# A change to a kernel

A Trainium2 kernel in raw Bass. Each change is traced through the code before it is run; then its result is given, and at the end why.

## The kernel

This version passes the check below. Parts that the changes do not touch are left out, as marked.

~~~python
from contextlib import ExitStack
import concourse.bass as bass
import concourse.mybir as mybir
import numpy as np
F32 = mybir.dt.float32
F32R = mybir.dt.float32r
ALU = mybir.AluOpType
ACT = mybir.ActivationFunctionType
AX = mybir.AxisListType
P = 128
D = 512
NF = D // P
HEADS, HD = 16, 32
GROUPS = HEADS // 4
DFF = 2048
NM = DFF // P
TOK = 512
NB = TOK // P
SUP = 1024
CH = 32
NC = SUP // CH
NU = GROUPS * NC
TC = TOK // CH
TU = GROUPS * TC
K2, V2, Q2, P2, B2 = range(5)
# ... lines 26 to 32 stand in the diff
    j = (p % CH)[:, None]
# ... lines 34 to 42 stand in the diff
PROJ = [("b", 0)] + [(k, g4) for g4 in range(GROUPS) for k in ("v", "q", "k")]
PROJ_AT = {kg: j for j, kg in enumerate(PROJ)}
# ... lines 45 to 48 left out
def solver_slots(systems):
    slots = [[] for _ in range(2 * NC * systems)]
    turn = 1200
    for s in range(1, systems):
        steps = [("turn", n, turn) for n in range(GROUPS)]
        for j in range(1, CH - 1):
            w = 3 * (CH - 1 - j) * j + 64
            steps += [("mul", j, w), ("add", j, w)]
        steps += [("back", n, turn) for n in range(GROUPS)]
        begin, end = max(0, 2 * (NC * (s - 1) - 8)), 2 * (NC * s - 8)
        share = sum(w for _, _, w in steps) / (end - begin - 1)
        credit, at = 0, 0
        for half in range(begin, end):
# ... lines 62 to 71 stand in the diff
    NBLK = T // P
    x_v = a["L0_attn_x"].rearrange("a (t b p) d -> (a t) p b d", b=NB, p=P)
    out_v = out.rearrange("a (t b p) d -> (a t) p b d", b=NB, p=P)
    x1_v = x1_d.rearrange("(t b p) d -> t p b d", b=NB, p=P)
    z_v = z_d.rearrange("(t b p) d -> t p b d", b=NB, p=P)
# ... lines 77 to 87 left out
    def heads(b):
        return b.rearrange("p h j -> p (h j)")
    with ExitStack() as top:
        def sems(names):
            return [top.enter_context(nc.semaphore(n)) for n in names.split()]
        def sbuf(stack, name, shape, dt=F32):
            return stack.enter_context(nc.sbuf_tensor(name, shape, dt))
        bank = [top.enter_context(nc.psum_tensor(f"bank{i}", [P, 512], F32)) for i in range(8)]
        cst = sbuf(top, "cst", [P, C_END])
        win = sbuf(top, "win", [P, NF, P])
        wout = sbuf(top, "wout", [P, D])
        w1t = sbuf(top, "w1t", [P, 8])
        b1t = sbuf(top, "b1t", [P, 8])
        w2t = sbuf(top, "w2t", [P, 8])
        bint = sbuf(top, "bint", [P, 1])
        b2t = sbuf(top, "b2t", [P, 1])
        boutb = sbuf(top, "boutb", [P, D])
# ... lines 105 to 113 stand in the diff
        d_x, d_x1, (p_win, p_wout) = sems("d_x0 d_x1"), sems("d_s0 d_s1"), sems("p_win p_wout")
        d_stage = sems(" ".join(f"d_stage{i}" for i in range(8)))
        STAGED2 = 32
        STAGED3 = [48] * 4 + [16] * 4
        with ExitStack() as st:
            kb2 = [sbuf(st, f"kb{i}", [P, TC, GROUPS, CH]) for i in range(2)]
            vb = sbuf(st, "vb", [P, TC, GROUPS, CH])
            qk = sbuf(st, "qk", [P, 2, TC, GROUPS, CH])
            pb = sbuf(st, "pb", [P, TC, GROUPS, CH])
            rawk = sbuf(st, "rawk", [P, TC, GROUPS, CH])
            kbuf = sbuf(st, "kbuf", [P, TC, GROUPS, CH])
            ltb = sbuf(st, "ltb", [P, TC, GROUPS, CH])
            sq = sbuf(st, "sq", [P, TC, CH])
# ... lines 127 to 133 stand in the diff
            wbeta = rawk[:, 0:4, :, :].rearrange("p k g c -> p k (g c)")
            wp["b"] = sbuf(st, "wb_hi", [P, NF, P], F32R), sbuf(st, "wb_lo", [P, NF, P], F32R)
# ... lines 136 to 158 stand in the diff
        v_bn0, v_ag0, v_nm0, v_xb, v_g, v_x1, v_bn1, v_ag1, v_nm1, v_ri, v_h, v_lo = sems(
            "v_bn0 v_ag0 v_nm0 v_xb v_g v_x1 v_bn1 v_ag1 v_nm1 v_ri v_h v_lo")
        v_bs, v_V, v_K, v_nrm, v_rn, v_kn, v_KT, v_kbT, v_lt, v_P, v_wbc, v_wb, v_wlo = sems(
            "v_bs v_V v_K v_nrm v_rn v_kn v_KT v_kbT v_lt v_P v_wbc v_wb v_wlo")
        o_z, o_rs0, o_rs1, o_ri, o_bg, o_pow, o_kb = sems("o_z o_rs0 o_rs1 o_ri o_bg o_pow o_kb")
        def product(e, o, lhs, rhs, first, last):
# ... lines 165 to 167 left out
        def sp_project(e):
# ... lines 169 to 181 left out
            def store_v(t):
                e.wait_ge(v_V, 4 * t + 4)
                e.dma_start(slot(t, V2), chunked(vb[:, :, :, :])).then_inc(d_v, 16)
# ... lines 185 to 187 left out
            def store_k(t):
                e.wait_ge(v_kn, 4 * t + 4)
                e.dma_start(slot(t, K2), chunked(kb2[t % 2][:, :, :, :])).then_inc(d_k, 16)
# ... lines 191 to 193 left out
            def store_gram(t):
                e.wait_ge(v_lt, 16 * t + 16)
                e.dma_start(lt_d[t // 2, :, (t % 2) * TC:(t % 2 + 1) * TC, :, :], ltb[:, :, :, :]).then_inc(d_lts, 16)
                e.wait_ge(v_P, 16 * t + 16)
                e.dma_start(slot(t, P2), chunked(pb[:, :, :, :])).then_inc(d_p, 16)
            def load_weights(i):
                j = i % 8
# ... lines 201 to 206 stand in the diff
            e.dma_start(wbraw[:, :, :], a["L0_attn_wbeta"].rearrange("(k p) h -> p k h", p=P)).then_inc(d_w1, 16)
            for h in range(4):
                e.dma_start(bbeta[32 * h:32 * h + GROUPS, :],
# ... lines 210 to 217 left out
            for i in range(8, 12):
                load_weights(i)
# ... lines 220 to 230 stand in the diff
                store_q(t)
            store_k(NT - 1)
            store_b(NT - 1)
            store_gram(NT - 1)
        def pe_project(e):
# ... lines 236 to 255 left out
            def hidden(t):
                e.wait_ge(a_xT, 4 * t + 4)
                bank_free(WIN_BANK)
                for f in range(NF):
                    m = e.matmul(bank[WIN_BANK][:, :], win[:, f, :], xT1[:, f, :], start=f == 0, stop=f == NF - 1)
                m.then_inc(p_win, 1)
                released[WIN_BANK] = a_relu, 8 * t + 8
            def ffn_out(t):
                e.wait_ge(v_g, 8 * t + 8)
# ... lines 265 to 271 stand in the diff
                kind, g4 = PROJ[j]
                bk, c = (13 * t + j) % 3, slice(g4 * P, (g4 + 1) * P)
# ... lines 274 to 276 left out
                elif t == 0 and g4 == 0:
# ... lines 278 to 337 left out
        def act_project(e):
# ... lines 339 to 351 left out
                             scale=rs_x1[:, NB * t + b:NB * t + b + 1]).then_inc(a_y1, 1)
            def x_turned(t, f):
# ... lines 354 to 359 stand in the diff
                if f == 0:
                    if t:
# ... lines 362 to 364 left out
                e.activation(hT1[0][:, f, :], bank[H_BANK[f]][:, :], ACT.Copy,
                             scale=ln1[:, f:f + 1]).then_inc(a_hi, 1)
            def relus(t, *hs):
                for h in hs:
                    if h == 0:
                        e.wait_ge(p_win, t + 1)
# ... lines 371 to 418 left out
            def split(i):
                e.wait_ge(d_stage[i % 8], 16 * (i // 8 + 1))
                e.activation(pieces1[i][1], stage1[i % 8], ACT.Copy).then_inc(a_whi, 1)
# ... lines 422 to 511 left out
        def dve_project(e):
# ... lines 513 to 522 left out
            def shift0(t):
                e.wait_ge(o_rs0, 2 * t + 2)
                e.scalar_tensor_tensor(nm1[:, :], mv1[0][:, :, 0], -1.0, rs1[:, :],
                                       ALU.mult, ALU.mult).then_inc(v_nm0, 1)
            def add_bout(t, b):
                i = t % 2
                e.wait_ge(a_y0, 4 * t + b + 1)
                if t == 0 and b == 0:
# ... lines 531 to 547 stand in the diff
                    e.wait_ge(p_wout, 4 * t + b + 1)
                    e.wait_ge(v_xb, 4 * t + b + 1)
                    e.tensor_tensor(X[t % 2][:, b, :], bank[6 + b % 2][:, :], X[t % 2][:, b, :],
                                    ALU.add).then_inc(v_x1, 1)
# ... lines 552 to 561 left out
            def shift1(t):
                u = slice(NB * t, NB * t + NB)
                e.wait_ge(o_rs1, 2 * t + 2)
                e.scalar_tensor_tensor(nm_x1[:, u], mv1[1][:, :, 0], -1.0, rs_x1[:, u],
                                       ALU.mult, ALU.mult).then_inc(v_nm1, 1)
                e.tensor_tensor(ri[:, :], rs_x1[:, u], rs_x1[:, u], ALU.mult).then_inc(v_ri, 1)
                e.wait_ge(v_ri, 3 * t + 1)
                e.tensor_tensor(ri[:, :], ri[:, :], mv1[1][:, :, 1], ALU.mult).then_inc(v_ri, 1)
                e.wait_ge(v_ri, 3 * t + 2)
                e.tensor_scalar(ri[:, :], ri[:, :], RMS_EPS, None, ALU.add).then_inc(v_ri, 1)
            def scale_h(t, b):
# ... lines 573 to 575 left out
                e.tensor_scalar(Y[t % 2][:, b, :], Y[t % 2][:, b, :], ri[:, b:b + 1], None,
                                ALU.mult).then_inc(v_h, 1)
            def h_low(t, f):
                e.wait_ge(a_hi, 4 * t + f + 1)
                e.scalar_tensor_tensor(hT1[1][:, f, :], bank[H_BANK[f]][:, :], ln1[:, f:f + 1], hT1[0][:, f, :],
                                       ALU.mult, ALU.subtract).then_inc(v_lo, 1)
            def turn_beta(t):
# ... lines 583 to 585 left out
                e.transpose(flat(bs[:, :, :]), proj[(13 * t) % 2][:, :]).then_inc(v_bs, 1)
            def turn_v(t, g4):
# ... lines 588 to 591 left out
                e.transpose(vb[:, :, g4, :], blocks(proj[n % 2][:, :])).then_inc(v_V, 1)
# ... lines 593 to 598 left out
            def norms(t, g4):
                e.wait_ge(a_sq, 4 * t + g4 + 1)
                e.tensor_reduce(nrm[:, g4 * TC:(g4 + 1) * TC], sq[:, :, :], AX.X, ALU.add).then_inc(v_nrm, 1)
            def scale_k(t, g4):
                u, n = slice(g4 * TC, (g4 + 1) * TC), 4 * t + g4
                K = kb2[t % 2][:, :, g4, :]
# ... lines 605 to 613 stand in the diff
                e.transpose(qk[:, 1, :, g4, :], K).then_inc(v_KT, 1)
            def turn_kb(t, g4):
                e.wait_ge(o_kb, 4 * t + g4 + 1)
                e.transpose(rawk[:, :, g4, :], kbuf[:, :, g4, :]).then_inc(v_kbT, 1)
            def mask(t, n):
                g4, c = n // 4, slice(4 * (n % 4), 4 * (n % 4) + 4)
                gb = bank[6 + n % 2][:, 0:4 * WIDE].rearrange("p (u s i) -> p u s i", s=2, i=CH)
                e.wait_ge(p_gram, 16 * t + n + 1)
                if t:
                    e.wait_ge(d_lts, 16 * t)
                    e.wait_ge(d_p, 16 * t)
                e.tensor_tensor(ltb[:, c, g4, :], gb[:, :, 1, :], gmask[:, 0:1, :].broadcast_to([P, 4, CH]),
# ... lines 626 to 631 stand in the diff
            e.wait_ge(d_par, PAR)
            e.scalar_tensor_tensor(b1t[:, :], w1t[:, :], bint[:, 0:1], b1t[:, :],
                                   ALU.mult, ALU.add).then_inc(v_fold, 1)
# ... lines 635 to 642 left out
            for h in range(4):
                e.tensor_copy(wbeta[:, :, 32 * h:32 * h + GROUPS], wbraw[:, :, h:HEADS:4]).then_inc(v_wbc, 1)
            e.wait_ge(a_wb, 1)
            e.tensor_tensor(wp["b"][1][:, :, :], wbeta, wp["b"][0][:, :, :], ALU.subtract).then_inc(v_wb, 1)
# ... lines 647 to 682 left out
            for t in range(NT):
# ... lines 684 to 704 left out
                if t + 2 < NT:
                    shift0(t + 2)
# ... lines 707 to 712 stand in the diff
                    mask(t - 1, 5)
                turn_v(t, 1)
# ... lines 715 to 781 left out
        def pool_project(e):
# ... lines 783 to 789 left out
            def deviation1(t):
                u = slice(NB * t, NB * t + NB)
                e.wait_ge(v_ag1, t + 1)
                e.tensor_scalar(rs_x1[:, u], mv1[1][:, :, 1], LN_EPS, None, ALU.add).then_inc(o_rs1, 1)
# ... lines 794 to 798 left out
            def betas(t):
# ... lines 800 to 802 left out
                e.tensor_copy(bg1[t % 2][:, :, :], bs[:, :, 0:GROUPS]).then_inc(o_bg, 1)
            def root(t, g4):
                e.wait_ge(v_nrm, 4 * t + g4 + 1)
                u = slice(g4 * TC, (g4 + 1) * TC)
                e.tensor_tensor(nrm[:, u], nrm[:, u], pos_half.broadcast_to([P, TC]), ALU.pow).then_inc(o_pow, 1)
            def beta_k(t, g4):
                e.wait_ge(v_kn, 4 * t + g4 + 1)
# ... lines 810 to 812 left out
                    e.wait_ge(v_kbT, 4 * (t - 1) + g4 + 1)
                else:
# ... lines 815 to 820 stand in the diff
            deviation0(0)
            deviation1(0)
            inverse(0)
            deviation0(1)
            for t in range(NT):
                betas(t)
# ... lines 827 to 836 stand in the diff
                    deviation1(t + 1)
                root(t, 1)
# ... lines 839 to 845 stand in the diff
        with ExitStack() as st:
            wo = sbuf(st, "wo_hi", [P, NF, D], F32R), sbuf(st, "wo_lo", [P, NF, D], F32R)
            bo = sbuf(st, "bo", [P, D])
            ringA = sbuf(st, "ringA", [P, 4, 3, P])
            ringB = sbuf(st, "ringB", [P, 4, 3, P])
            lt = sbuf(st, "lt", [P, NC, GROUPS, CH])
            xt = [sbuf(st, f"xt{i}", [P, NC, GROUPS, CH]) for i in range(2)]
            sysf = sbuf(st, "sysf", [P, GROUPS, CH * (CH + 1)])
            tmp = sbuf(st, "tmp", [P, GROUPS, 16 * 15])
            nR = [sbuf(st, f"nR{i}", [P, GROUPS, CH]) for i in range(2)]
            de = [sbuf(st, f"de{i}", [P, GROUPS, HD]) for i in range(2)]
            sT = [sbuf(st, f"sT{i}", [P, GROUPS, HD]) for i in range(2)]
            oh = sbuf(st, "oT_hi", [P, GROUPS, P], F32R), sbuf(st, "oT_lo", [P, GROUPS, P], F32R)
            x1b = [sbuf(st, f"x1b{i}", [P, D]) for i in range(2)]
            zb = [sbuf(st, f"zb{i}", [P, D]) for i in range(2)]
        stage2 = [b[:, :] for b in x1b + zb]
        RK, RV, RX = range(3)
        RQ, RP, RB = range(3)
        sysb = sysf[:, :, 0:CH * CH].rearrange("p n (i j) -> p n i j", i=CH)
        diagonal = sysf[:, :, :].rearrange("p n (i x) -> p n i x", x=CH + 1)[:, :, :, 0]
        SLOTS = solver_slots(NS)
        SOLVES = 2 * (CH - 2)
        B_WO, B_R, B_DELTA, B_STATE, B_OUT = 0, (1, 3), (4, 5), 6, (7, 2)
        d_bo, d_lt = sems("d_bo d_lt")
# ... lines 870 to 878 stand in the diff
        def pair_bank(q):
# ... lines 880 to 896 stand in the diff
                e.dma_start(ringB[:, c % 4, :, :], heads_d[c, :, Q2:B2 + 1, :]).then_inc(d_B[c % 4], 16)
            def load_x1(blk):
                i = blk % 2
# ... lines 900 to 931 stand in the diff
                    load_x1(blk + 1)
# ... lines 933 to 943 stand in the diff
            def tiles(out, lhsT, rhs, first):
                for n in range(GROUPS):
                    for h in range(4):
                        r = slice(32 * h, 32 * h + 32)
                        m = e.matmul(out[r, n, :], lhsT[r, n, :], rhs[r, n, :], start=first and n == 0, stop=True,
                                     skip_group_check=True)
                return m
            def split(b):
                return b.rearrange("p (n d) -> p n d", n=GROUPS)
            def place(j):
# ... lines 954 to 956 left out
            def values(j):
                tiles(place(j), split(ringA[:, j, RX, :]), split(ringA[:, j, RV, :]), j % 2 == 0)
            def keys(j):
                tiles(split(bank[B_R[j % 2]][:, 0:P]), split(ringA[:, j, RK, :]), split(ringA[:, j, RX, :]),
                      True).then_inc(p_R, 1)
            def ahead(j):
                values(j)
                keys(j)
            def delta(j):
# ... lines 966 to 973 stand in the diff
                for k in ks:
                    f, (x, y) = k // 3, ((0, 0), (0, 1), (1, 0))[k % 3]
                    m = e.matmul(bank[B_WO][:, :], oh[x][:, f, :], wo[y][:, f, :], start=k == 0, stop=k == 11)
# ... lines 977 to 1019 stand in the diff
                        e.reg_add(now, now, 1)
                        delta(j)
                        if j == 0:
                            e.wait_ge(d_B[0], slot_b)
                            e.wait_ge(v_olo, out)
                            e.reg_add(out, out, 4)
                        out_state(j)
                        if j == 0:
                            e.wait_ge(d_A[2], slot_a)
                            e.wait_ge(d_A[3], slot_a)
# ... lines 1030 to 1035 left out
                        elif j == 3:
                            e.wait_ge(d_A[0], next_a)
                            e.wait_ge(d_A[1], next_a)
                            e.reg_add(next_a, next_a, 32)
                            ahead(0)
                        e.wait_ge(a_delta, now)
                        if j < 3:
                            e.wait_ge(d_B[j + 1], slot_b)
# ... lines 1044 to 1050 left out
                        elif j == 1:
                            e.wait_ge(v_olo, out)
                            e.wait_ge(v_z, out)
                            e.reg_add(out, out, 4)
                            out_product(range(0, 4))
                        elif j == 2:
# ... lines 1057 to 1098 stand in the diff
                             ACT.Copy).then_inc(a_delta, 2)
            def state(c):
                e.wait_ge(p_state, c + 1)
# ... lines 1102 to 1109 stand in the diff
                e.wait_ge(d_x1b[i], 16 * (blk // 2 + 1))
                if blk >= 2:
# ... lines 1112 to 1132 stand in the diff
            normalize(NBLK - 1)
        def dve_delta(e):
            def turn(s, n):
                if n == 0:
                    e.wait_ge(d_lt, 16 * (s + 1))
                if s:
                    e.wait_ge(v_back, 4 * (s - 1) + n + 1)
                e.transpose(sysb[:, n, :, :], lt[:, :, n, :].rearrange("p c i -> p i c")).then_inc(v_turn, 1)
            def back(s, n):
                e.wait_ge(v_sol, SOLVES * (s + 1))
                if n == 0:
# ... lines 1144 to 1151 stand in the diff
                tt = tmp[:, 0:3, 0:rows * j].rearrange("p n (i k) -> p n i k", i=rows)
                if kind == "mul":
                    if j == 1:
                        e.wait_ge(v_turn, 4 * s + 4)
                    else:
                        e.wait_ge(v_sol, n)
                    e.tensor_tensor(tt, N[:, :, j + 1:CH, j:j + 1].broadcast_to([P, 3, rows, j]),
                                    N[:, :, j:j + 1, 0:j].broadcast_to([P, 3, rows, j]), ALU.mult).then_inc(v_sol, 1)
                else:
                    e.wait_ge(v_sol, n + 1)
                    e.tensor_tensor(N[:, :, j + 1:CH, 0:j], N[:, :, j + 1:CH, 0:j], tt, ALU.add).then_inc(v_sol, 1)
            def solver(c, half):
                for s, kind, j in SLOTS[2 * c + half]:
                    if kind == "turn":
                        turn(s, j)
                    elif kind == "back":
                        back(s, j)
                    else:
                        solve(s, kind, j)
            def low(q):
                e.wait_ge(a_ohi, q + 1)
# ... lines 1173 to 1193 stand in the diff
                    low(2 * blk - 1)
                if at == 3:
# ... lines 1196 to 1202 left out
        def pool_delta(e):
            def solve(s, kind, j):
                rows, n = CH - 1 - j, (SOLVES + 1) * s + 2 * j - 1
                N = sysb[:, 3, :, :]
                tt = tmp[:, 3, 0:rows * j].rearrange("p (i k) -> p i k", i=rows)
                if kind == "mul":
                    if j == 1:
                        e.wait_ge(v_turn, 4 * s + 4)
                        e.memset(diagonal, 1.0).then_inc(o_sol, 1)
                    else:
                        e.wait_ge(o_sol, n)
                    e.tensor_tensor(tt, N[:, j + 1:CH, j:j + 1].broadcast_to([P, rows, j]),
                                    N[:, j:j + 1, 0:j].broadcast_to([P, rows, j]), ALU.mult).then_inc(o_sol, 1)
                else:
                    e.wait_ge(o_sol, n + 1)
                    e.tensor_tensor(N[:, j + 1:CH, 0:j], N[:, j + 1:CH, 0:j], tt, ALU.add).then_inc(o_sol, 1)
# ... lines 1219 to 1222 left out
            def add_bo(blk):
                i = blk % 2
                e.wait_ge(a_y2, blk + 1)
                if blk == 0:
                    e.wait_ge(d_bo, 16)
# ... lines 1228 to 1236 stand in the diff
                    add_bo(blk - 1)
                solver(c, 0)
                solver(c, 1)
            add_bo(NBLK - 1)
# ... lines 1241 to 1397 left out
        def act_dense(e):
# ... lines 1399 to 1449 left out
            def split(i):
                e.wait_ge(d_stage[i % 8], STAGED3[i % 8] + 16 * (i // 8 + 1))
                e.activation(pieces3[i][1], stage3[i % 8], ACT.Copy).then_inc(a_whi3, 1)
# ... lines 1453 to 1489 left out
        def dve_dense(e):
# ... lines 1491 to 1541 left out
            def split(i):
                e.wait_ge(a_whi3, i + 1)
                e.tensor_tensor(pieces3[i][2], stage3[i % 8], pieces3[i][1], ALU.subtract).then_inc(v_wlo3, 1)
# ... lines 1545 to 1586 left out
        def pool_dense(e):
# ... lines 1588 to 1590 left out
            def add_x1(t, b):
# ... lines 1592 to 1599 left out
                e.tensor_tensor(z[:, b, :], z[:, b, :], b2b[:, :], ALU.add).then_inc(o_sb, 1)
            def deviation(t):
# ... lines 1602 to 1604 left out
                e.tensor_scalar(rs3[:, :], mv3[:, :, 1], LN_EPS, None, ALU.add).then_inc(o_rs3, 1)
                e.wait_ge(o_rs3, 2 * t + 1)
                e.tensor_tensor(rs3[:, :], rs3[:, :], neg_half, ALU.pow).then_inc(o_rs3, 1)
            def add_bout(t, b):
                e.wait_ge(a_y3, 4 * t + b + 1)
                e.tensor_tensor(Z[t % 2][:, b, :], Z[t % 2][:, b, :], boutb[:, :], ALU.add).then_inc(o_xb3, 1)
# ... lines 1611 to 1624 left out
        block = top.enter_context(nc.Block())
        @block.sync
# ... lines 1627 to 1632 stand in the diff
                e.wait_ge(s, 16 * (NT // 2))
            e.drain().then_inc(done1, 1)
            sp_delta(e)
            e.wait_ge(done2, 4)
            for s in d_z:
                e.wait_ge(s, 16 * (NBLK // 2))
# ... lines 1639 to 1641 left out
        def _(e):
            act_project(e)
            e.drain().then_inc(done1, 1)
# ... lines 1645 to 1648 left out
        def _(e):
            dve_project(e)
            e.drain().then_inc(done1, 1)
# ... lines 1652 to 1655 left out
        def _(e):
            pool_project(e)
            e.drain().then_inc(done1, 1)
# ... lines 1659 to 1662 left out
        def _(e):
            pe_project(e)
            e.drain().then_inc(done1, 1)
# ... lines 1666 to 1672 left out
def kernel(**inputs):
# ... lines 1674 to 1679 left out
    arrays, args = {}, {}
    for name in _INS:
        v = _np.ascontiguousarray(inputs[name])
        arrays[f"in_{name}"] = v
        args[name] = nc.dram_tensor(f"in_{name}", v.shape, _mybir.dt.from_np(v.dtype), kind="ExternalInput").ap()
    arrays["consts"] = shape_constants()
    consts = nc.dram_tensor("consts", arrays["consts"].shape, f32, kind="ExternalInput").ap()
    shape = inputs['L0_attn_x'].shape
    T = shape[1]
    out = nc.dram_tensor("out", shape, f32, kind="ExternalOutput").ap()
    x1_d = nc.dram_tensor("x1_scratch", (T, D), f32).ap()
# ... lines 1691 to 1696 stand in the diff
~~~

## The check

Each version is built for the chip and then run in the instruction-level simulator with its race detector on. The run must end, and the outputs must be finite and agree with the reference within bounds. A version can fail by a data race, a semaphore race, a deadlock, NaN or inf, wrong values, a read of memory that it has not written, or a refusal by the build. The simulator fills memory that was never written with NaN and refuses most reads of bytes that still belong to an earlier tile.

## Change 1, to the kernel above

~~~diff
--- before.py
+++ after.py
@@ -26,7 +26,7 @@
 WIDE = 2 * CH
 LN_EPS, RMS_EPS, NORM_EPS = 1e-5, 1e-6, 1e-6
 SHORT = {"allow_slow_non_contiguous": True}
-C_ID, C_GM, C_BD, C_EYE, C_POW, C_END = 0, 128, 192, 196, 228, 244
+C_ID, C_GM, C_POW, C_END = 0, 128, 192, 204
 def shape_constants():
     c = np.zeros((P, C_END), np.float32)
     p = np.arange(P)
@@ -34,9 +34,7 @@
     i = np.arange(CH)[None, :]
     c[:, C_ID:C_GM] = np.eye(P)
     c[:, C_GM:C_GM + 32] = -1.0 * (j < i)
-    c[:, C_GM + 32:C_BD] = j <= i
-    c[:, C_BD:C_EYE] = (p // 32)[:, None] == np.arange(4)
-    c[:, C_EYE:C_POW] = j == i
+    c[:, C_GM + 32:C_POW] = j <= i
     c[:, C_POW:C_POW + 8] = -0.5
     c[:, C_POW + 8:C_END] = 0.5
     return c
@@ -62,10 +60,10 @@
             credit += share
             while at < len(steps) and (credit > 0 or half == end - 1):
                 credit -= steps[at][2]
-                slots[half].append((s, *steps[at][:2]))
+                slots[half].append((s - 1, *steps[at][:2]))
                 at += 1
     return slots
-def macaron(nc, a, consts, out, x1_d, z_d, heads_d, lt_d):
+def macaron(nc, a, consts, out, x1_d, z_d, heads_d, lt_d, xt_d):
     T = a["L0_attn_x"].shape[1]
     NT, NS = T // TOK, T // SUP
     CHUNKS = NS * NC
@@ -105,9 +103,7 @@
         rs_x1 = sbuf(top, "rs_x1", [P, NBLK])
         nm_x1 = sbuf(top, "nm_x1", [P, NBLK])
         ident = cst[:, C_ID:C_GM]
-        gmask = cst[:, C_GM:C_BD].rearrange("p (s i) -> p s i", s=2)
-        bdmask = cst[:, C_BD:C_EYE]
-        eye = cst[:, C_EYE:C_POW]
+        gmask = cst[:, C_GM:C_POW].rearrange("p (s i) -> p s i", s=2)
         neg_half, pos_half = cst[:, C_POW:C_POW + 4], cst[:, C_POW + 8:C_POW + 9]
         d_par, o_zb2, a_half, v_fold, done1, done2 = sems("d_par o_zb2 a_half v_fold done1 done2")
         PAR = 16 * 15
@@ -127,7 +123,6 @@
             bs = sbuf(st, "bs", [P, TC, CH])
             bg1 = [sbuf(st, f"bg{i}", [P, TC, GROUPS]) for i in range(2)]
             nrm = sbuf(st, "nrm", [P, TU])
-            rn = sbuf(st, "rn", [P, TU])
             stage1 = [every(b[:, 4 * n:4 * n + 4, :, :]) for b in (kbuf, ltb) for n in range(4)]
             wp = {n: (sbuf(st, f"w{n}_hi", [P, NF, D], F32R), sbuf(st, f"w{n}_lo", [P, NF, D], F32R))
                   for n in KINDS}
@@ -136,23 +131,37 @@
             bias = {n: sbuf(st, f"b{n}", [P, GROUPS]) for n in KINDS}
             bbeta = sbuf(st, "bbeta", [P, 1])
             ln1 = sbuf(st, "ln1", [P, NF])
-            wbraw = sbuf(st, "wbraw", [P, NF, HEADS])
             X = [sbuf(st, f"X{i}", [P, NB, D]) for i in range(2)]
             Y = [sbuf(st, f"Y{i}", [P, NB, D]) for i in range(2)]
             xT1 = sbuf(st, "xT", [P, NF, TOK])
             hT1 = sbuf(st, "hT_hi", [P, NF, TOK], F32R), sbuf(st, "hT_lo", [P, NF, TOK], F32R)
             relu1 = [sbuf(st, f"relu{i}", [P, TOK]) for i in range(2)]
-            g1 = [sbuf(st, f"g{i}", [P, TOK]) for i in range(2)]
+            g1 = sbuf(st, "g1", [P, TOK])
             stats1 = [sbuf(st, f"stats{i}", [P, NB, 6]) for i in range(2)]
             mv1 = [sbuf(st, f"mv{i}", [P, NB, 2]) for i in range(2)]
             rs1 = sbuf(st, "rs", [P, NB])
             nm1 = sbuf(st, "nm", [P, NB])
             ri = sbuf(st, "ri", [P, NB])
+            sys0 = sbuf(st, "sys0", [P, CH * (CH + 1)])
+            tmp0 = sbuf(st, "tmp0", [P, 16 * 15])
             proj = [sbuf(st, f"proj{i}", [P, TOK]) for i in range(2)]
+            wbraw = proj[1][:, 0:NF * HEADS].rearrange("p (k h) -> p k h", h=HEADS)
         pieces1 = [(a[f"L0_attn_w{n}"][k * P:(k + 1) * P, :], wp[n][0][:, k, :], wp[n][1][:, k, :])
                    for n in KINDS for k in range(NF)]
         d_w1, d_k, d_v, d_q, d_b, d_p, d_lts = sems("d_w d_k d_v d_q d_b d_p d_lts")
         SMALL1 = 16 * 9
+        AT0, EACH0 = 3, 3
+        lt0 = xT1[:, 0:2, :].rearrange("p f x -> p (f x)").rearrange("p (c i) -> p c i", i=CH)
+        xt0 = xT1[:, 2:4, :].rearrange("p f x -> p (f x)").rearrange("p (c i) -> p c i", i=CH)
+        N0 = sys0[:, 0:CH * CH].rearrange("p (i j) -> p i j", i=CH)
+        diagonal0 = sys0[:, :].rearrange("p (i x) -> p i x", x=CH + 1)[:, :, 0]
+        SOLVES0 = 2 * (CH - 2)
+        d_lt0, d_xt0, v_turn0, v_back0, o_sol0 = sems("d_lt0 d_xt0 v_turn0 v_back0 o_sol0")
+        def group_in(t):
+            n, r = divmod(t - AT0, EACH0)
+            return n if r == 0 and 0 <= n < GROUPS else None
+        def group_out(t):
+            return group_in(t - EACH0)
         p_xt, p_ht, p_proj, p_gram = sems("p_xt p_ht p_proj p_gram")
         a_y0, a_y1, a_xT, a_hi, a_relu, a_ev, a_sq, a_whi, a_wb = sems(
             "a_y0 a_y1 a_xT a_hi a_relu a_ev a_sq a_whi a_wb")
@@ -201,6 +210,17 @@
                 if i >= 8:
                     e.wait_ge(v_wlo, i - 8 + 1)
                 e.dma_start(stage1[j], pieces1[i][0]).then_inc(d_stage[j], 16)
+            def load_system0(t):
+                n = group_in(t)
+                if n is not None:
+                    e.wait_ge(d_lts, 32)
+                    e.wait_ge(p_win, min(t + 2, NT))
+                    e.dma_start(lt0, lt_d[0, :, :, n, :]).then_inc(d_lt0, 16)
+            def store_system0(t):
+                n = group_out(t)
+                if n is not None:
+                    e.wait_ge(v_back0, n + 1)
+                    e.dma_start(xt_d[:, :, n, :].rearrange("c p i -> p c i"), xt0).then_inc(d_xt0, 16)
             load_x(0)
             load_x(1)
             e.wait_ge(o_z, 2)
@@ -220,11 +240,13 @@
             for t in range(NT):
                 if t + 2 < NT:
                     load_x(t + 2)
+                load_system0(t)
                 if t:
                     store_k(t - 1)
                     store_b(t - 1)
                 if t + 1 < NT:
                     store_x1(t + 1)
+                store_system0(t)
                 if t:
                     store_gram(t - 1)
                 store_v(t)
@@ -265,7 +287,7 @@
                 for b in range(NB):
                     bk = 6 + b % 2
                     bank_free(bk)
-                    e.matmul(bank[bk][:, :], g1[t % 2][:, b * P:(b + 1) * P], wout[:, :],
+                    e.matmul(bank[bk][:, :], g1[:, b * P:(b + 1) * P], wout[:, :],
                              start=True, stop=True).then_inc(p_wout, 1)
                     released[bk] = v_x1, 4 * t + b + 1
             def project(t, j):
@@ -354,6 +376,11 @@
                 e.wait_ge(p_xt, 4 * t + f + 1)
                 if t and f == 0:
                     e.wait_ge(p_win, t)
+                if f == 0 and t >= 2:
+                    if group_in(t - 2) is not None:
+                        e.wait_ge(v_turn0, group_in(t - 2) + 1)
+                    if group_out(t - 2) is not None:
+                        e.wait_ge(d_xt0, 16 * (group_out(t - 2) + 1))
                 e.activation(xT1[:, f, :], bank[X_BANK[f]][:, :], ACT.Copy).then_inc(a_xT, 1)
             def h_turned(t, f):
                 e.wait_ge(p_ht, 4 * t + f + 1)
@@ -531,17 +558,16 @@
                     e.wait_ge(a_half, 2)
                 e.tensor_tensor(X[i][:, b, :], X[i][:, b, :], boutb[:, :], ALU.add).then_inc(v_xb, 1)
             def sums(t, *hs):
-                g = g1[t % 2]
                 for h in hs:
                     e.wait_ge(a_relu, 8 * t + h + 1)
                     if h == 0:
-                        if t >= 2:
-                            e.wait_ge(p_wout, 4 * (t - 1))
-                        e.tensor_scalar(g[:, :], relu1[0][:, :], w2t[:, 0:1], b2t[:, 0:1],
+                        if t:
+                            e.wait_ge(p_wout, 4 * t)
+                        e.tensor_scalar(g1[:, :], relu1[0][:, :], w2t[:, 0:1], b2t[:, 0:1],
                                         ALU.mult, ALU.add).then_inc(v_g, 1)
                     else:
                         e.wait_ge(v_g, 8 * t + h)
-                        e.scalar_tensor_tensor(g[:, :], relu1[h % 2][:, :], w2t[:, h:h + 1], g[:, :],
+                        e.scalar_tensor_tensor(g1[:, :], relu1[h % 2][:, :], w2t[:, h:h + 1], g1[:, :],
                                                ALU.mult, ALU.add).then_inc(v_g, 1)
             def add_ffn(t):
                 for b in range(NB):
@@ -605,9 +631,9 @@
                 e.wait_ge(o_pow, n + 1)
                 e.tensor_scalar(nrm[:, u], nrm[:, u], NORM_EPS, None, ALU.add).then_inc(v_rn, 1)
                 e.wait_ge(v_rn, 2 * n + 1)
-                e.reciprocal(rn[:, u], nrm[:, u]).then_inc(v_rn, 1)
+                e.reciprocal(nrm[:, u], nrm[:, u]).then_inc(v_rn, 1)
                 e.wait_ge(v_rn, 2 * n + 2)
-                e.tensor_tensor(K, K, rn[:, u].unsqueeze(2).broadcast_to([P, TC, HD]), ALU.mult).then_inc(v_kn, 1)
+                e.tensor_tensor(K, K, nrm[:, u].unsqueeze(2).broadcast_to([P, TC, HD]), ALU.mult).then_inc(v_kn, 1)
                 e.wait_ge(v_kn, n + 1)
                 if t:
                     e.wait_ge(p_gram, 16 * (t - 1) + 4 * g4 + 4)
@@ -626,6 +652,18 @@
                                 ALU.mult).then_inc(v_lt, 1)
                 e.tensor_tensor(pb[:, c, g4, :], gb[:, :, 0, :], gmask[:, 1:2, :].broadcast_to([P, 4, CH]),
                                 ALU.mult).then_inc(v_P, 1)
+            def system0(t):
+                n = group_out(t)
+                if n is not None:
+                    e.wait_ge(o_sol0, SOLVES0 * (n + 1))
+                    e.wait_ge(p_win, min(t + 2, NT))
+                    e.transpose(xt0.rearrange("p c i -> p i c"), N0).then_inc(v_back0, 1)
+                n = group_in(t)
+                if n is not None:
+                    e.wait_ge(d_lt0, 16 * (n + 1))
+                    if n:
+                        e.wait_ge(v_back0, n)
+                    e.transpose(N0, lt0.rearrange("p c i -> p i c")).then_inc(v_turn0, 1)
             def split(i):
                 e.wait_ge(a_whi, i + 1)
                 e.tensor_tensor(pieces1[i][2], stage1[i % 8], pieces1[i][1], ALU.subtract).then_inc(v_wlo, 1)
@@ -707,6 +745,7 @@
                     add_bout(t + 2, 0)
                 if t + 1 < NT:
                     sums(t + 1, 4, 5)
+                system0(t)
                 turn_k(t, 0)
                 if t:
                     mask(t - 1, 4)
@@ -815,6 +854,26 @@
                     e.wait_ge(v_wlo, 12)
                 e.tensor_tensor(kbuf[:, :, g4, :], kb2[t % 2][:, :, g4, :],
                                 bg1[t % 2][:, :, g4:g4 + 1].broadcast_to([P, TC, HD]), ALU.mult).then_inc(o_kb, 1)
+            def solve0(n, k):
+                j, base = k // 2 + 1, SOLVES0 * n
+                rows = CH - 1 - j
+                tt = tmp0[:, 0:rows * j].rearrange("p (i k) -> p i k", i=rows)
+                if k == 0:
+                    e.wait_ge(v_turn0, n + 1)
+                    e.memset(diagonal0, 1.0)
+                if k:
+                    e.wait_ge(o_sol0, base + k)
+                if k % 2 == 0:
+                    e.tensor_tensor(tt, N0[:, j + 1:CH, j:j + 1].broadcast_to([P, rows, j]),
+                                    N0[:, j:j + 1, 0:j].broadcast_to([P, rows, j]), ALU.mult).then_inc(o_sol0, 1)
+                else:
+                    e.tensor_tensor(N0[:, j + 1:CH, 0:j], N0[:, j + 1:CH, 0:j], tt, ALU.add).then_inc(o_sol0, 1)
+            def system0(t, place):
+                for n in range(GROUPS):
+                    at = 4 * (t - AT0 - EACH0 * n) + place - 2
+                    if 0 <= at < 10:
+                        for k in range(6 * at, 6 * at + 6):
+                            solve0(n, k)
             e.memset(b2t[:, :], 0.0).then_inc(o_zb2, 1)
             e.memset(wbeta, 0.0).then_inc(o_z, 1)
             e.memset(bbeta[:, :], 0.0).then_inc(o_z, 1)
@@ -827,10 +886,12 @@
                 if t:
                     beta_k(t - 1, 2)
                     root(t - 1, 3)
+                system0(t, 0)
                 if t + 2 < NT:
                     deviation0(t + 2)
                 if t:
                     beta_k(t - 1, 3)
+                system0(t, 1)
                 root(t, 0)
                 beta_k(t, 0)
                 if t + 1 < NT:
@@ -839,7 +900,9 @@
                 if t + 1 < NT:
                     inverse(t + 1)
                 beta_k(t, 1)
+                system0(t, 2)
                 root(t, 2)
+                system0(t, 3)
             beta_k(NT - 1, 2)
             root(NT - 1, 3)
             beta_k(NT - 1, 3)
@@ -870,9 +933,8 @@
         d_A, d_B = sems("d_A0 d_A1 d_A2 d_A3"), sems("d_B0 d_B1 d_B2 d_B3")
         d_x1b, d_z = sems("d_xb0 d_xb1"), sems("d_z0 d_z1")
         p_R, p_delta, p_state, p_o, p_wo = sems("p_R p_delta p_state p_o p_wo")
-        a_wohi, a_R0, a_delta, a_state, a_y2, a_ohi = sems(
-            "a_wohi a_R0 a_delta a_state a_y2 a_ohi")
-        v_wolo, v_turn, v_sol, v_back, v_olo, v_z = sems("v_wolo v_turn v_sol v_back v_olo v_z")
+        a_wohi, a_delta, a_state, a_y2, a_ohi = sems("a_wohi a_delta a_state a_y2 a_ohi")
+        v_turn, v_sol, v_back, v_olo, v_z = sems("v_turn v_sol v_back v_olo v_z")
         o_s0, o_sol, o_yb = sems("o_s0 o_sol o_yb")
         def pair_half(b, q):
             return b[:, :, q % 2 * 2 * CH:(q % 2 + 1) * 2 * CH]
@@ -880,17 +942,23 @@
             return bank[B_OUT[q % 2]][:, 0:2 * P].rearrange("p (n t) -> p n t", n=GROUPS)
         def sp_delta(e):
             def load_system(s):
-                if s:
-                    e.wait_ge(v_turn, 4 * s)
+                if s >= 2:
+                    e.wait_ge(v_turn, 4 * (s - 1))
                 e.dma_start(lt[:, :, :, :], lt_d[s]).then_inc(d_lt, 16)
             def load_a(c):
+                chunk = c if c < CHUNKS else c - 4
+                s = chunk // NC
                 if c >= 4:
                     e.wait_ge(p_R, c - 3)
-                if c % NC == 0:
-                    e.wait_ge(v_back, 4 * (c // NC) + 4)
-                e.dma_start(ringA[:, c % 4, RK:RV + 1, :], heads_d[c, :, K2:V2 + 1, :]).then_inc(d_A[c % 4], 16)
-                e.dma_start(ringA[:, c % 4, RX, :],
-                            xt[(c // NC) % 2][:, c % NC, :, :].rearrange("p n i -> p (n i)")).then_inc(d_A[c % 4], 16)
+                if s and c % NC == 0:
+                    e.wait_ge(v_back, 4 * s)
+                e.dma_start(ringA[:, c % 4, RK:RV + 1, :], heads_d[chunk, :, K2:V2 + 1, :]).then_inc(d_A[c % 4], 16)
+                if s:
+                    e.dma_start(ringA[:, c % 4, RX, :],
+                                xt[s % 2][:, chunk % NC, :, :].rearrange("p n i -> p (n i)")).then_inc(d_A[c % 4], 16)
+                else:
+                    e.dma_start(ringA[:, c % 4, RX, :],
+                                xt_d[chunk].rearrange("p n i -> p (n i)")).then_inc(d_A[c % 4], 16)
             def load_b(c):
                 if c >= 4:
                     e.wait_ge(p_o, c - 3)
@@ -900,32 +968,36 @@
                 if blk >= 2:
                     e.wait_ge(a_y2, blk - 1)
                 elif blk == 0:
-                    e.wait_ge(v_wolo, 4)
+                    e.wait_ge(v_z, 16)
                 e.dma_start(x1b[i][:, :], x1_d[blk * P:(blk + 1) * P, :]).then_inc(d_x1b[i], 16)
             def store_z(blk):
-                e.wait_ge(v_z, 8 * blk + 16)
+                e.wait_ge(v_z, 8 * blk + 24)
                 e.dma_start(z_d[blk * P:(blk + 1) * P, :], zb[blk % 2][:, :]).then_inc(d_z[blk % 2], 16)
-            load_system(0)
+            for c in range(2):
+                load_a(c)
+            load_b(0)
+            for c in range(2, 4):
+                load_a(c)
+            for c in range(1, 4):
+                load_b(c)
             for k in range(NF):
                 e.dma_start(stage2[k], a["L0_attn_wo"][k * P:(k + 1) * P, :]).then_inc(d_stage[k], 16)
+            load_system(1)
             e.dma_start(bo[:, :], row(a["L0_attn_bo"], D)).then_inc(d_bo, 16)
-            load_system(1)
-            for c in range(4):
-                load_b(c)
-            for c in range(6):
+            for c in range(4, 6):
                 load_a(c)
             load_x1(0)
             load_x1(1)
             for blk in range(NBLK + 1):
                 c = 4 * blk
-                if c % NC == 0 and c // NC + 2 < NS:
-                    load_system(c // NC + 2)
-                if c + 6 < CHUNKS:
+                if c + 6 < CHUNKS + 2:
                     load_a(c + 6)
                 if c + 4 < CHUNKS:
                     load_b(c + 4)
-                if c + 7 < CHUNKS:
+                if c + 7 < CHUNKS + 2:
                     load_a(c + 7)
+                if c % NC == 12 and c // NC + 2 < NS:
+                    load_system(c // NC + 2)
                 if blk >= 2:
                     store_z(blk - 2)
                 if 1 <= blk and blk + 1 < NBLK:
@@ -933,11 +1005,11 @@
                 if c + 5 < CHUNKS:
                     load_b(c + 5)
                     load_b(c + 6)
-                if c + 8 < CHUNKS:
+                if c + 8 < CHUNKS + 2:
                     load_a(c + 8)
                 if c + 7 < CHUNKS:
                     load_b(c + 7)
-                if c + 9 < CHUNKS:
+                if c + 9 < CHUNKS + 2:
                     load_a(c + 9)
             store_z(NBLK - 1)
         def pe_delta(e):
@@ -966,8 +1038,8 @@
                 tiles(place(j), nR[j % 2], sT[j % 2], False).then_inc(p_delta, 1)
             def out_state(j):
                 tiles(outputs(j), sT[j % 2], split(ringB[:, j, RQ, :]), j % 2 == 0)
-            def state(j, first=False):
-                tiles(split(bank[B_STATE][:, 0:P]), split(ringB[:, j, RB, :]), de[j % 2], first).then_inc(p_state, 1)
+            def state(j):
+                tiles(split(bank[B_STATE][:, 0:P]), split(ringB[:, j, RB, :]), de[j % 2], False).then_inc(p_state, 1)
             def out_delta(j):
                 tiles(outputs(j), de[j % 2], split(ringB[:, j, RP, :]), False).then_inc(p_o, 1)
             def out_product(ks):
@@ -977,43 +1049,19 @@
                     if k == 11:
                         m.then_inc(p_wo, 1)
             e.wait_ge(done1, 5)
+            e.wait_ge(o_s0, 1)
+            e.matmul(bank[B_STATE][:, 0:P], heads(sT[0][:, :, :]), heads(sT[0][:, :, :]), start=True, stop=True)
             for j in range(2):
                 e.wait_ge(d_A[j], 32)
                 ahead(j)
-            for j in range(4):
-                if j:
-                    e.wait_ge(a_state, 2 * j)
-                else:
-                    e.wait_ge(o_s0, 1)
-                    e.wait_ge(a_R0, 1)
-                delta(j)
-                e.wait_ge(d_B[j], 16)
-                out_state(j)
-                if j == 0:
-                    e.wait_ge(d_A[2], 32)
-                    ahead(2)
-                elif j == 1:
-                    keys(3)
-                elif j == 3:
-                    e.wait_ge(d_A[0], 64)
-                    ahead(0)
-                e.wait_ge(a_delta, 2 * j + 2)
-                state(j, j == 0)
-                out_delta(j)
-                if j == 0:
-                    e.wait_ge(d_A[3], 32)
-                    values(3)
-                elif j == 3:
-                    e.wait_ge(d_A[1], 64)
-                    ahead(1)
             with e.register("now") as now, e.register("out") as out, e.register("slot_a") as slot_a, \
                     e.register("next_a") as next_a, e.register("slot_b") as slot_b:
-                e.reg_mov(now, 8)
+                e.reg_mov(now, 1)
                 e.reg_mov(out, 4)
-                e.reg_mov(slot_a, 64)
-                e.reg_mov(next_a, 96)
-                e.reg_mov(slot_b, 32)
-                with nc.Fori(1, NBLK - 1, 1, engines=bass.OrderedEngineSet([mybir.EngineType.PE]),
+                e.reg_mov(slot_a, 32)
+                e.reg_mov(next_a, 64)
+                e.reg_mov(slot_b, 16)
+                with nc.Fori(0, NBLK, 1, engines=bass.OrderedEngineSet([mybir.EngineType.PE]),
                              hint_back_edge=True, head_slot={mybir.EngineType.PE: 0}):
                     for j in range(4):
                         e.wait_ge(a_state, now)
@@ -1057,42 +1105,15 @@
                             out_product(range(8, 12))
                         else:
                             ahead(1)
-            for j in range(4):
-                c = CHUNKS - 4 + j
-                e.wait_ge(a_state, 2 * c)
-                delta(j)
-                e.wait_ge(d_B[j], 16 * NBLK)
-                if j == 0:
-                    e.wait_ge(v_olo, 2 * c - 4)
-                out_state(j)
-                if j == 0:
-                    e.wait_ge(d_A[2], 32 * NBLK)
-                    ahead(2)
-                elif j == 1:
-                    keys(3)
-                elif j == 2:
-                    out_product(range(4, 8))
-                e.wait_ge(a_delta, 2 * c + 2)
-                state(j)
-                out_delta(j)
-                if j == 0:
-                    e.wait_ge(d_A[3], 32 * NBLK)
-                    values(3)
-                elif j == 1:
-                    e.wait_ge(v_olo, 2 * c - 2)
-                    e.wait_ge(v_z, 2 * c - 2)
-                    out_product(range(0, 4))
-                elif j == 2:
-                    out_product(range(8, 12))
-            e.wait_ge(v_olo, 2 * CHUNKS)
-            e.wait_ge(v_z, 2 * CHUNKS)
+            e.wait_ge(v_olo, 2 * CHUNKS + 8)
+            e.wait_ge(v_z, 2 * CHUNKS + 8)
             out_product(range(12))
         def act_delta(e):
             def keys(c):
                 e.wait_ge(p_R, c + 1)
                 m = e.activation(heads(nR[c % 2][:, :, :]), bank[B_R[c % 2]][:, 0:P], ACT.Copy, scale=-1.0)
                 if c == 0:
-                    m.then_inc(a_R0, 1)
+                    m.then_inc(a_state, 2)
             def delta(c):
                 e.wait_ge(p_delta, c + 1)
                 e.activation(heads(de[c % 2][:, :, :]), bank[B_DELTA[(c // 2) % 2]][:, c % 2 * P:(c % 2 + 1) * P],
@@ -1102,8 +1123,7 @@
                 e.activation(heads(sT[(c + 1) % 2][:, :, :]), bank[B_STATE][:, 0:P], ACT.Copy).then_inc(a_state, 2)
             def high(q):
                 e.wait_ge(p_o, 2 * q + 2)
-                if q >= 2:
-                    e.wait_ge(p_wo, q // 2)
+                e.wait_ge(p_wo, q // 2 + 1)
                 e.activation(pair_half(oh[0], q), pair_bank(q), ACT.Copy).then_inc(a_ohi, 1)
             def normalize(blk):
                 i = blk % 2
@@ -1112,21 +1132,25 @@
                     e.wait_ge(d_z[i], 16 * (blk // 2))
                 e.activation(zb[i][:, :], x1b[i][:, :], ACT.Identity, bias=nm_x1[:, blk:blk + 1],
                              scale=rs_x1[:, blk:blk + 1]).then_inc(a_y2, 1)
-            e.wait_ge(done1, 5)
-            for k in range(NF):
+            def split_wo(k):
                 e.wait_ge(d_stage[k], STAGED2 + 16)
                 e.activation(wo[0][:, k, :], stage2[k], ACT.Copy).then_inc(a_wohi, 1)
+            e.wait_ge(done1, 5)
+            e.wait_ge(o_s0, 1)
             keys(0)
             for c in range(CHUNKS):
                 blk, at = divmod(c, 4)
+                if at == 3:
+                    high(2 * blk)
                 delta(c)
                 if c + 1 < CHUNKS:
                     keys(c + 1)
                 if at == 0 and blk:
                     high(2 * blk - 1)
-                if at == 3:
-                    high(2 * blk)
                 state(c)
+                if c == 0:
+                    for k in range(NF):
+                        split_wo(k)
                 if at == 0 and blk:
                     normalize(blk - 1)
             high(CHUNKS // 2 - 1)
@@ -1144,8 +1168,8 @@
                     e.wait_ge(o_sol, (SOLVES + 1) * (s + 1))
                     if s >= 2:
                         for j in range(4):
-                            e.wait_ge(d_A[j], 32 * (NC // 4) * (s - 1))
-                e.transpose(xt[s % 2][:, :, n, :].rearrange("p c i -> p i c"), sysb[:, n, :, :]).then_inc(v_back, 1)
+                            e.wait_ge(d_A[j], 32 * (NC // 4) * s)
+                e.transpose(xt[(s + 1) % 2][:, :, n, :].rearrange("p c i -> p i c"), sysb[:, n, :, :]).then_inc(v_back, 1)
             def solve(s, kind, j):
                 rows, n = CH - 1 - j, SOLVES * s + 2 * (j - 1)
                 N = sysb[:, 0:3, :, :]
@@ -1173,21 +1197,16 @@
                 e.tensor_tensor(pair_half(oh[1], q), pair_bank(q), pair_half(oh[0], q), ALU.subtract).then_inc(v_olo, 4)
             def add_out(blk):
                 i = blk % 2
-                e.wait_ge(p_wo, blk + 1)
+                e.wait_ge(p_wo, blk + 2)
                 e.wait_ge(o_yb, blk + 1)
                 e.tensor_tensor(zb[i][:, :], bank[B_WO][:, :], zb[i][:, :], ALU.add).then_inc(v_z, 8)
             e.wait_ge(done1, 5)
-            e.memset(tmp[:, 0, 0:1], 0.0).then_inc(v_z, 8)
-            for n in range(GROUPS):
-                turn(0, n)
-            for j in range(1, CH - 1):
-                solve(0, "mul", j)
-                solve(0, "add", j)
-            for n in range(GROUPS):
-                back(0, n)
+            e.memset(oh[0][:, :, :].bitcast(F32), 0.0)
+            e.memset(oh[1][:, :, :].bitcast(F32), 0.0).then_inc(v_olo, 8)
             for k in range(NF):
                 e.wait_ge(a_wohi, k + 1)
-                e.tensor_tensor(wo[1][:, k, :], stage2[k], wo[0][:, k, :], ALU.subtract).then_inc(v_wolo, 1)
+                m = e.tensor_tensor(wo[1][:, k, :], stage2[k], wo[0][:, k, :], ALU.subtract)
+            m.then_inc(v_z, 16)
             for c in range(CHUNKS):
                 blk, at = divmod(c, 4)
                 if at == 0 and blk:
@@ -1228,9 +1247,6 @@
                 e.tensor_tensor(zb[i][:, :], zb[i][:, :], bo[:, :], ALU.add).then_inc(o_yb, 1)
             e.wait_ge(done1, 5)
             e.memset(sT[0][:, :, :], 0.0).then_inc(o_s0, 1)
-            for j in range(1, CH - 1):
-                solve(0, "mul", j)
-                solve(0, "add", j)
             for c in range(CHUNKS):
                 blk, at = divmod(c, 4)
                 if at == 1 and blk:
@@ -1627,6 +1643,7 @@
         def _(e):
             sp_project(e)
             e.wait_ge(done1, 4)
+            e.wait_ge(d_xt0, 16 * GROUPS)
             for s in (d_k, d_v, d_q, d_b, d_p, d_lts):
                 e.wait_ge(s, 16 * NT)
             for s in d_x1:
@@ -1691,6 +1708,7 @@
     z_d = nc.dram_tensor("z_scratch", (T, D), f32).ap()
     heads_d = nc.dram_tensor("heads_scratch", (T // CH, P, 5, GROUPS * CH), f32).ap()
     lt_d = nc.dram_tensor("lt_scratch", (T // SUP, P, NC, GROUPS, CH), f32).ap()
-    macaron(nc, args, consts, out, x1_d, z_d, heads_d, lt_d)
+    xt_d = nc.dram_tensor("xt_scratch", (NC, P, GROUPS, CH), f32).ap()
+    macaron(nc, args, consts, out, x1_d, z_d, heads_d, lt_d, xt_d)
     r = _run(nc, [arrays], core_ids=[0])
     return r.results[0]["out"]
~~~

### Trace

1. Hunks in order.
 - Constants: `C_END` becomes 204, `bdmask` and `eye` go.
 - `solver_slots` emits `s - 1`; new DRAM `xt_d`.
 - Phase 1 memory: `rn`, second `g1` and own `wbraw` go; `sys0`, `tmp0` come; `lt0`, `xt0` alias `xT1`; `wbraw` aliases `proj[1]`.
 - Phase 1 work: SP `load_system0`/`store_system0`, ACT waits in `x_turned`, DVE `sums`, `scale_k`, `system0`, Pool `solve0`.
 - Phase 2: `a_state`, `v_z`, `v_olo`, `p_wo` offsets; SP order and two extra `load_a`; peeled PE chunks folded into the loop; a zero matmul on `B_STATE`; ACT `high` earlier; `back` into `xt[(s + 1) % 2]`.
 - SP end: waits `d_xt0`, 64.

2. Constants. The mask is columns 128 to 192, -0.5 is 192 to 200, 0.5 is 200 to 204. `neg_half` takes 192 to 196 and `pos_half` takes 200. Both are filled.

3. Space, phase 1, bytes per partition. Eight-KiB bufs kb×2, vb, qk×2, pb, rawk, kbuf, ltb: 73728. sq, bs, bg, nrm: 4864. wp for v, q, k: 49152; wb: 4096. X, Y: 32768. xT 8192, hT 16384, relu 4096, g1 2048, stats/mv/rs/nm/ri 304, sys0 4224, tmp0 960, proj 4096, small biases 68. Sum 204980. Top: 816 + 2048×3 + 96 + 8 + 512 = 7576. Total 212556. The Trainium skill (SBUF) gives about 208 KiB usable, 212992. It fits by a few hundred bytes; rounding the tiny tensors to 32 bytes adds about 200, still under.

4. Which trips run? `group_in` is t = 3, 6, 9, 12 and `group_out` is 6, 9, 12, 15. The final wait of 64 needs NT of at least 16. `min(t + 2, NT)` matters only if t = 15 is the last trip, consistent with NT = 16, T = 8192; the shape itself is not printed.

5. Are `lt0`/`xt0` free? At t = 3 SP waits `p_win` 5, so hidden(4) has read `xT1`. `x_turned(5, 0)` waits `v_turn0` 1 before it overwrites. At t = 6, `x_turned(8, 0)` waits `v_turn0` 2 and `d_xt0` 16. At t = 15, `p_win` 16 is the last hidden, and no x_turned(17) follows. `lt_d[0]` is complete: `d_lts` 32 comes from store_gram(0) and (1), issued at SP trips 1 and 2, and store_gram(2) is issued only after the load.

6. Could SP block in a cycle? `p_win` t + 2 is needed already by DVE `sums(t + 1, 4, 5)`, which stands before `system0(t)` and `turn_k(t, 0)`. Those need store_v(t-1) and store_gram(t-2), both issued in SP trip t-1. `store_system0(t)` follows `store_x1(t + 1)`, so `x_turned(t + 2, 0)` must come after the last relus of t + 1 on ACT; the ACT order is left out. Printed lines show no cycle.

7. Pool. `at = 4 * (t - 3 - 3n) + place - 2`: t = 3 places 2, 3 give 0, 1; t = 4 gives 2 to 5; t = 5 gives 6 to 9. That is 60 values of k, j 1 to 30, `tt` at most 240 elements. DVE waits `o_sol0` 60(n+1) at t = 6. The `diagonal0` memset has no increment: is it ordered with the DVE read? The products never touch the diagonal. The GPSIMD page says a core takes the next instruction after finishing its share of the previous, and completion needs all eight, so the later increment covers the memset. `tmp0` reuse by the next group passes through `v_back0` and `v_turn0`.

8. In-place `nrm`: reciprocal waits `v_rn` 2n+1, the multiply waits 2n+2, and `v_kn` n+1 is waited before the next `norms` of those columns. `g1`: `sums(t, 0)` waits `p_wout` 4t, all of ffn_out(t-1), whose add_ffn belongs to the prior trip since store_x1(t+1) stands in trip t. `wbraw`: ACT makes `wb_hi` from `wbeta`, which derives from `wbraw`, before it evacuates projections into `proj[1]`; the exact waits are left out.

9. PE registers. Chunk 0: `a_state` >= 1 is met by keys(0) adding 2. `now` becomes 2, and `a_delta` 2 is delta(0). Chunk c needs `a_state` 2c+1, so 2c+2, keys(0) plus states 0 to c-1. In block b `slot_a` is 32(b+1) and `next_a` 32(b+2). The last block wants `d_A[0]`, `d_A[1]` at 32(NBLK+1): loads CHUNKS and CHUNKS+1 go to slots 0 and 1, issued at blk NBLK-2, and read chunk CHUNKS-4 onward. Their writes to banks 1, 3 and a delta bank come after ACT has read them.

10. Output counters. `v_olo` starts at 8: block b wants 8b+4, thus low(2b-2), then 8b+8, thus low(2b-1). `v_z` starts at 16: 8b+8 means add_out(b-2). Final 2·CHUNKS+8 agrees for both. store_z waits 16+8(blk+1) = 8blk+24. Block 0 multiplies zeroed `oh` into bank 0; `high(0)` waits `p_wo` 1, and add_out(blk) waits blk+2, the right product.

11. Does block 0 hang? PE j = 1 waits `v_z` 8, needing `split_wo` after ACT state(0), which needs nothing of PE beyond j = 0. `high(0)` stands before delta(3) and needs out_product(8..12) at j = 2, which PE reaches after delta(2). SP load_x1(0) waits `v_z` 16, with load_a(0..5) and load_b(0..3) already issued. No cycle. That same wait keeps normalize off `zb` while stage data is read.

12. `B_STATE`: zero matmul with start sets the bits on columns 0 to 128 in all quadrants, so later unstarted tiles add onto 0. `sT[0]` is guarded by `o_s0`. The `oh` memsets bitcast to F32 in SBUF; zeros are valid float32r bits, and in-order DVE makes the increment on the second cover the first.

13. Solver. load_system(1) gives `d_lt` 16 for turn(0); load_system(2) waits `v_turn` 4, issued at c = 12 while turn(1) is at c = 24. System 1 is written to xt[1]; load_a(32) waits `v_back` 4. back(2) overwrites xt[1] after `d_A` 512 per slot, chunks to 63. Chunks 0 to 31 use `xt_d`, finished by `d_xt0` 64.

14. Forecast: the counters agree at first, middle and last trips. The riskiest access is `lt0`/`xt0` over `xT1`, closed by `e.wait_ge(v_turn0, ...)`, `e.wait_ge(d_xt0, ...)` and `p_win`. Residual doubt lies in left-out ACT order, the float32r bitcast and the narrow space margin. A pass is expected.

Verdict before the run: it passes the check (chance of passing: 80 in 100).

### Result

The version passed the check.

## Why change 1 passed

A near version failed with a data race:

~~~text
RaceCondition: Single-core race (core 0)
READ(zb0) without proper synchronization with prior op WRITE(zb0) which is DVE instruction #1819, but this READ is only synchronized with DVE instructions through #1818. The current op is SDMA packets on HWDGE queue of SP (qSPDynamicHW) engines 0,1,2,3,4,5,6,7,8,9,10,11,12,13,14,15 (#211 on engine 0).
Prior Instruction I-12625 : DVE TensorTensor out=[dt.float32@zb0_set:[[512, 128], [1, 512]]] in=[dt.float32@bank0_set:[[512, 128], [1, 512]], dt.float32@zb0_set:[[512, 128], [1, 512]]] op=AluOpType.add  update:S[v_z]+=8
[cut]
~~~

From that version to this one:

~~~diff
--- before.py
+++ after.py
@@ -972,5 +972,5 @@
                 e.dma_start(x1b[i][:, :], x1_d[blk * P:(blk + 1) * P, :]).then_inc(d_x1b[i], 16)
             def store_z(blk):
-                e.wait_ge(v_z, 8 * blk + 16)
+                e.wait_ge(v_z, 8 * blk + 24)
                 e.dma_start(z_d[blk * P:(blk + 1) * P, :], zb[blk % 2][:, :]).then_inc(d_z[blk % 2], 16)
             for c in range(2):
~~~

The `v_z` count could most easily have broken. Before the change a DVE memset gave `v_z` 8, so `add_out(blk)` brought it to 8 + 8(blk + 1) = 8·blk + 16, exactly what `store_z` waited for.

Now the last `wo` low split does `m.then_inc(v_z, 16)`, so `add_out(blk)` finishes at 16 + 8(blk + 1) = 8·blk + 24. The version waits for that number.

The near version kept `8 * blk + 16`. For block 0 the weight split alone meets it; for a later block `add_out(blk - 1)` does. The DMA may then read `zb[blk % 2]` before the bias-and-product add has written it. The message names this pair: the SP-queue READ(zb0) against DVE #1819, the TensorTensor on bank0 and zb0 with `S[v_z]+=8`, with synchronization only through #1818. The block number is not printed.

The rule is in the code and the message: a wait for a compute instruction must ask for more than the count that stands before the producer's own increment. The other `v_z` and `v_olo` users agree with the new bases: PE block b wants 8b + 8 of `v_z`, which is `add_out(b - 2)`, and the last product wants 2·CHUNKS + 8 of both. `add_out` itself moved to `blk + 2`, for the extra zero product.

The trace in hindsight. Step 10 decided it: it recounted `v_z` from its new base of 16 and matched 8·blk + 24, the very wait whose old value raced. The space sum recounts to 212556 bytes, with a few hundred spare. Steps 6, 8 and 9 lean on left-out lines: the ACT order, the waits on `wbraw`, and the second step of `now`. Steps 3 and 4 infer T = 8192, which is not printed. The pass settles, for the build and simulator, the doubts of step 14 about the ACT order, the float32r bitcast and the space margin; behaviour on a chip was not run.

To carry over. When a change alters the starting value of a semaphore, or moves which instruction supplies it, recompute every wait on it as base plus all increments up to and including that of the needed producer, including waits in other engines' queues such as a store DMA.
